# A change to a kernel

A Trainium2 kernel in raw Bass. Each change is traced through the code before it is run; then its result is given, and at the end why.

## The inputs

From the reference program:

~~~python
kernel_name = 'mk_gnn_resnorm_d1_gnn_r32_ecaa13'
_drawn_inputs = setup_inputs
def setup_inputs(seed: int=0):
    np.random.seed(seed)
    _w = jnp.asarray
    def _rec_inputs():
        import jax
        import jax.numpy as jnp
        _gk = jax.random.key(seed)
        x = -7.329e-05 + 0.9999 * jax.random.normal(jax.random.fold_in(_gk, 1), (50000, 512), jnp.float32)
        _s = jax.random.randint(jax.random.fold_in(_gk, 2), (12500,), 0, 50000, jnp.int32)
        _d = jax.random.randint(jax.random.fold_in(_gk, 3), (12500,), 0, 50000, jnp.int32)
        _loop = jnp.arange(50000, dtype=jnp.int32)
        src = jnp.concatenate([_s, _d, _loop])
        dst = jnp.concatenate([_d, _s, _loop])
        _o = jnp.argsort(dst, stable=True)
        src = src[_o]
        dst = dst[_o]
        return (x, src, dst)
    x, src, dst = _rec_inputs()
    def _L0_gnn_setup():
        import jax, jax.numpy as jnp
        import numpy as np
        N = 3125
        E = 25000
        D_IN = 512
        D_OUT = 512
        EPS = 1e-05
        key = jax.random.key(seed)
        k = jax.random.split(key, 7)
        x = jax.random.normal(k[0], (N, D_IN), dtype=jnp.float32)
        edge_index = jax.random.randint(k[1], (2, E), 0, N, dtype=jnp.int64)
        W_l = jax.random.normal(k[2], (D_OUT, D_IN), dtype=jnp.float32) * 0.02
        b_l = jnp.zeros((D_OUT,), dtype=jnp.float32)
        W_r = jax.random.normal(k[3], (D_OUT, D_IN), dtype=jnp.float32) * 0.02
        gamma = jnp.ones((D_OUT,), dtype=jnp.float32)
        beta = jnp.zeros((D_OUT,), dtype=jnp.float32)
        return {'x': x, 'edge_index': edge_index, 'W_l': W_l, 'b_l': b_l, 'W_r': W_r, 'gamma': gamma, 'beta': beta}
    _L0_gnn_all = _L0_gnn_setup()
    _L0_gnn_in = {k: v for k, v in _L0_gnn_all.items() if k in ('W_l', 'b_l', 'W_r', 'gamma', 'beta')}
    del _L0_gnn_all
    return {'x': x, 'src': src, 'dst': dst, 'L0_gnn_W_l': _L0_gnn_in['W_l'], 'L0_gnn_b_l': _L0_gnn_in['b_l'], 'L0_gnn_W_r': _L0_gnn_in['W_r'], 'L0_gnn_gamma': _L0_gnn_in['gamma'], 'L0_gnn_beta': _L0_gnn_in['beta']}
def setup_inputs(seed=0):
    import zlib
    import numpy as np
    out = dict(_drawn_inputs(seed))
    spreads = {'L0_gnn_b_l': (0.0, 0.1), 'L0_gnn_gamma': (1.0, 0.2), 'L0_gnn_beta': (0.0, 0.1)}
    factors = {}
    for name, (base, spread) in spreads.items():
        noise = np.random.default_rng([zlib.crc32(name.encode()), seed]).standard_normal(out[name].shape)
        drawn = base * np.exp(spread * noise) if base else spread * noise
        out[name] = jnp.asarray(drawn.astype(out[name].dtype))
    for name, factor in factors.items():
        out[name] = (out[name] * factor).astype(out[name].dtype)
    return out
~~~

## The kernel

This version passes the check below. Parts that the changes do not touch are left out, as marked.

~~~python
from contextlib import ExitStack
import concourse.bass as bass
from concourse import mybir
ALU = mybir.AluOpType
ACT = mybir.ActivationFunctionType
AX = mybir.AxisListType
F32 = mybir.dt.float32
F32R = mybir.dt.float32r
BF16 = mybir.dt.bfloat16
I32 = mybir.dt.int32
U32 = mybir.dt.uint32
P = 128
TG = 5
GR = TG * P
PW = 2 * P
WIN = 10
HW = (6, 7)
HOTS = sum(HW)
H1 = WIN - HW[1]
FRONT = 8
MIDDLE = 4
EARLY = 2
BEHIND = 1
REACH = 3
LAG = 3
HELD = 4
EMPTY = 1 << 16
EPS = 1e-5
NB2 = 9
def largest_divisor(n, most):
    return max(k for k in range(1, most + 1) if n % k == 0)
def kernel_body(
    nc, x, xT_whole, xT_part, src, dst, wT_l, b_l, wT_r, gamma, beta, out
):
    N, D = x.shape
    E = src.shape[0]
    KC = D // P
    G = N // GR
    LAST = N - G * GR
    U = G
    TILES = -(-N // P)
    LAST_ROWS = N - (TILES - 1) * P
    EB = largest_divisor(E, P)
    NB = E // EB
    BP = largest_divisor(NB, P)
    BC = NB // BP
    HALF = WIN // 2 * U
    assert D == KC * P and KC * P == 512 and 0 < LAST <= P and N + 2 * P < EMPTY and HALF <= 512
    assert G % 2 == 0 and (G - FRONT) % 2 == 0 and WIN * EB >= PW and G > FRONT + 8 and FRONT == MIDDLE + 4 and NB2 < G - 2
    CW = D + 8
    sum_dram = nc.dram_tensor("sum_scratch", (N, CW), F32).ap()
    mean_dram = nc.dram_tensor("mean_scratch", (N, D), F32).ap()
    h_dram = nc.dram_tensor("h_scratch", (N + 2 * P, D), F32).ap()
    def rows_in(g):
        return LAST if isinstance(g, int) and g == G else P
    def tiles_in(g):
        return 1 if isinstance(g, int) and g == G else TG
    def group_of(t, g):
        if isinstance(g, int) and g == G:
            return t[G * GR:N, :]
        return t[bass.ds(g * GR, GR), :].rearrange("(p t) f -> p t f", t=TG)
    def part_of(tile, g):
        return tile[0:LAST, 0, :] if isinstance(g, int) and g == G else tile
    def stored(g):
        return 8 * (g - g % 2) + 16
    with ExitStack() as ctx:
        def sem(name):
            return ctx.enter_context(nc.semaphore(name))
        def allocator(stack, side="left"):
            return lambda name, shape, dt: stack.enter_context(nc.sbuf_tensor(name, shape, dt, side=side))
        def ps(name):
            return ctx.enter_context(nc.psum_tensor(name, [P, 512], F32))
# ... lines 73 to 80 left out
        eps_c = sb("eps_c", [P, 1], F32)
# ... lines 82 to 118 left out
        before = s0("before", [BP, BC, U], BF16)
# ... lines 120 to 180 left out
        THERE, EARLY2, KEPT = 2, 3, 7
        hx = s2("hx", [P, NB2, 2, TG, D], F32)
        hb = [h_out[:, (G - 2) % 2], h_out[:, (G - 1) % 2], hx[:, 1, 0], *(hx[:, i, 0] for i in range(3, NB2))]
        xb = [hx[:, 0, 0], hx[:, 0, 1], hx[:, 1, 1], *(hx[:, i, 1] for i in range(3, NB2))]
        bn = [hb[NB2 - 1][:, i, :] for i in range(5)]
        sum2 = s2("sum2", [P, 4, 8], F32)
        ssq2 = s2("ssq2", [P, 4, 8], F32)
        nm2 = s2("nm2", [P, 4, 8], F32)
        sd2 = s2("sd2", [P, 4, 8], F32)
        rs2 = s2("rs2", [P, 4, 8], F32)
        nr2 = s2("nr2", [P, 4, 8], F32)
# ... lines 192 to 196 left out
        turn = [pe_, px, pz, psl, *pd]
        inverse = [p7[:, 8 * r:8 * r + 8] for r in range(4)]
        s_wl_in, s_wr_in, s_src, s_dst, s_vec = (sem(n) for n in (
            "wl_loaded", "wr_loaded", "src_loaded", "dst_loaded", "vec_loaded"))
# ... lines 201 to 244 left out
        s_x2 = [sem(f"x2_loaded{i}") for i in range(NB2)]
        s_os = [sem(f"out_stored{i}") for i in range(NB2)]
        s_mul, s_add, s_y, s_nm, s_q2, s_sd, s_rs, s_oa, s_od, s_on = (sem(n) for n in (
            "scaled", "shifted", "y_ready", "mean_ready", "squares2_ready", "deviation_ready", "offset_ready",
            "normalised_by_act", "inverse_ready", "normalised_by_dve"))
        block = ctx.enter_context(nc.Block())
        def lo_by_dve(g):
            return KC * g - KC * MIDDLE + KC + 1
        def turns():
            return range(-EARLY, G + LAG + 1)
        later = [(g, t) for g in range(FRONT, G + 1) for t in range(tiles_in(g))]
        def tiles_by(u):
            if u < 0:
                return TG * (u + EARLY + 1)
            if u >= U - REACH:
                return len(later)
            return TG * EARLY + (len(later) - HELD - TG * EARLY) * (u + 1) // (U - REACH)
        def tiles_at(u):
            return later[tiles_by(u - 1):tiles_by(u)]
        def lows(u, places):
            return lambda place: [g + 1 for i, (later_by, at) in enumerate(places) if at == place
                                  for n, (g, t) in enumerate(tiles_at(u - later_by)) if n == i and t == 2 and g < G]
        def pair_at(u):
            return u if 0 <= u < U else None
        def sums_of(g):
            return h_out[:, g % 2] if isinstance(g, int) and G - 2 <= g < G else hs[:, g % 2]
        def read_back(g):
            return s_sl_end[g - G + 2] if isinstance(g, int) and g >= G - 2 else s_sl[g % 2]
        def sums_at(u):
            return u - LAG if 0 <= u - LAG <= G else None
        def squares_of(g):
            return {G - 2: hs[:, (G - 1) % 2], G - 1: acc2}.get(g, sums_of(g)) if isinstance(g, int) else sums_of(g)
        def group_at(k):
            return k + (G - THERE if k < THERE else -THERE if k < G else 0)
        def loads_of(k):
            i = k % NB2
            return 16 * (k // NB2) + (0 if i < THERE else 16)
        def fine(k):
            return k < 1 or k >= G - 1
        def pieces(k):
            return ((0, 2), (2, TG)) if k == G - 1 else ((0, tiles_in(k)),)
        def scales(k):
            return [(t, t + 1) for t in range(tiles_in(k))] if k < 2 or k >= G - 3 else [(0, tiles_in(k))]
        def scaled(k, t):
            return sum(len(scales(j)) for j in range(k)) + 1 + [a <= t < b for a, b in scales(k)].index(True)
        def means(k, t):
            return sum(tiles_in(j) if fine(j) else 1 for j in range(k)) + 1 + (t if fine(k) else 0)
        def by_vector(k):
            return k in (G - 2, G)
        def by_act(k):
            return sum(tiles_in(j) for j in range(k + 1) if not by_vector(j))
        def piece_of(t, k, a, b):
            return group_of(t, group_at(k))[:, a:b, :] if k < G else group_of(t, k)
        def piece(tile, k, a, b):
            return tile[:, a:b, :] if k < G else part_of(tile, k)
        @block.sync
        def _(sp):
            def load_xT(g):
                b = g % 2 if isinstance(g, int) else None
                sp.dma_start(raw[:, b, :, 0:LAST] if g == G else raw[:, b],
                             xT_part if g == G else xT_whole[g]).then_inc(s_xt[b], 16)
# ... lines 306 to 310 left out
            def blocks(first, pattern):
                return bass.AP(dst.tensor, first * EB - 1, [*pattern, [1, wide]])
# ... lines 313 to 319 left out
            with nc.allow_non_contiguous_dma(reason="three short vectors, to each partition"):
                for m, v in enumerate((b_l, gamma, beta)):
                    sp.dma_start(vec_b[:, m], v.rearrange("(o f) -> o f", o=1).to_broadcast([P, D])).then_inc(s_vec, 16)
            sp.wait_ge(s_fz, 1)
            for h in range(2):
                sp.dma_start(h_dram[N + h * P:N + h * P + P, :], scale_b[:]).then_inc(s_fzd, 16)
            def after_group(g, b):
                if not isinstance(g, int) or g + 2 <= G:
                    sp.wait_ge(s_dm, TG * g + TG)
                    if isinstance(g, int) and g + 2 == G:
                        sp.dma_start(raw[:, b, :, 0:LAST], xT_part).then_inc(s_xt[b], 16)
                    else:
                        sp.dma_start(raw[:, b], xT_whole[g + 2]).then_inc(s_xt[b], 16)
                sp.wait_ge(s_ev, TG * g + tiles_in(g))
                sp.dma_start(group_of(h_dram, g), part_of(h_out[:, b], g)).then_inc(s_st[b], 16)
            for g in range(FRONT):
                after_group(g, g % 2)
            def load_sums(g):
                b = g % 2
                sp.wait_ge(s_st[b], stored(g))
                last = min(g + BEHIND, U - 1)
                for h in range(2):
                    for v in (last - 1, last):
                        sp.wait_ge(s_sc[h][v % 2], 16 * (v // 2) + 16)
                if G - 2 <= g < G:
                    sp.wait_ge(s_st[0], stored(G))
                    sp.wait_ge(s_st[1], stored(G - 1))
                elif g >= 2:
                    sp.wait_ge(s_a2, g - 1 if g < G else G - 3)
                sp.dma_start(part_of(sums_of(g), g), group_of(h_dram, g)).then_inc(read_back(g), 16)
            def load2_h(k):
                i = k % NB2
                if k < THERE:
                    return
                if k >= NB2:
                    sp.wait_ge(s_os[i], 16 * (k // NB2))
                for a, b in pieces(k):
                    sp.dma_start(piece(hb[i], k, a, b), piece_of(h_dram, k, a, b)).then_inc(s_h2[i] if a == 0 else s_h2e, 16)
            def load2_x(k):
                i = k % NB2
                sp.dma_start(part_of(xb[i], k), group_of(x, group_at(k))).then_inc(s_x2[i], 16)
            def load2(first, end):
                for k in range(first, end):
                    load2_h(k)
                    load2_x(k)
            sp.wait_ge(s_flag, 1)
            with sp.If(sp.value_load(left_over[0:1, 0:1], min_val=0, max_val=1) > 0):
                with sp.Fori(0, (G - FRONT) // 2 - 1) as q:
                    for b in range(2):
                        after_group(2 * q + (FRONT + b), b)
                for g in range(G - 2, G + 1):
                    after_group(g, g % 2)
                sp.wait_ge(s_zero, 1)
                with sp.Fori(0, TILES - 1) as d:
# ... lines 374 to 386 left out
                def mean_tile(d, n):
                    rows = bass.ds(d * P, n)
                    sp.dma_start(e_sum[0:n, :], sum_dram[rows, :]).then_inc(s_ml, 16)
                    sp.wait_ge(s_mm, d + 1)
                    sp.dma_start(mean_dram[rows, :], e_x[0:n, 0:D]).then_inc(s_ms, 16)
                    sp.wait_ge(s_ms, 16 * d + 16)
                    sp.sem_inc(s_mnext, 1)
# ... lines 394 to 399 left out
                def correct(g):
                    sp.dma_start(part_of(hs[:, 0], g), group_of(mean_dram, g)).then_inc(s_c[0], 16)
                    sp.dma_start(part_of(hs[:, 1], g), group_of(x, g)).then_inc(s_c[0], 16)
                    sp.dma_start(part_of(h_out[:, 0], g), group_of(h_dram, g)).then_inc(s_c[0], 16)
                    sp.wait_ge(s_c[6], TG * g + tiles_in(g))
                    sp.dma_start(group_of(h_dram, g), part_of(h_out[:, 0], g)).then_inc(s_c[7], 16)
                    sp.wait_ge(s_c[7], 16 * g + 16)
                    sp.sem_inc(s_mnext, 1)
                    sp.wait_ge(s_c[9], g + 1)
                    sp.sem_inc(s_mnext, 1)
# ... lines 410 to 412 left out
                sp.wait_ge(s_done, 1)
                for k in range(THERE):
                    sp.dma_start(hb[k], group_of(h_dram, group_at(k))).then_inc(read_back(group_at(k)), 16)
                load2(0, KEPT)
            with sp.Else():
                for u in turns():
                    for g, t in tiles_at(u):
                        if t == tiles_in(g) - 1:
                            after_group(g, g % 2)
                    if u == U - REACH:
                        sp.wait_ge(s_dm, TG * G + 1)
                        load2(0, THERE)
                    if sums_at(u + 1) is not None:
                        load_sums(sums_at(u + 1))
                    if u == U - 1:
                        sp.wait_ge(s_ge, 16 * U)
                        for h in range(2):
                            sp.wait_ge(s_gn[h], 16 * U)
                            sp.wait_ge(s_gf[h], 16 * U)
                        load2(THERE, EARLY2)
                sp.wait_ge(s_z, 2 * U)
                load2(EARLY2, KEPT)
# ... lines 435 to 438 left out
            def store2(k):
                i = k % NB2
                for a, b in pieces(k):
                    if by_vector(k):
                        sp.wait_ge(s_on, 1 + (k == G) * TG + b - 1)
                    else:
                        sp.wait_ge(s_oa, by_act(k) - tiles_in(k) + b)
                    sp.dma_start(piece_of(out, k, a, b), piece(hb[i], k, a, b)).then_inc(s_os[i], 16)
            for k in range(G + 1):
                store2(k)
# ... lines 449 to 454 left out
            for i in range(NB2):
                sp.wait_ge(s_os[i], 16 * sum(len(pieces(k)) for k in range(i, G + 1, NB2)))
        @block.tensor
        def _(pe):
# ... lines 459 to 478 left out
            def sum_blocks():
                pe.wait_ge(s_const, 2)
                pe.wait_ge(s_tot, 1)
                pe.matmul(psl[0:BP, 0:BC], tri[0:BP, 0:BP], tot_b[:], start=True, stop=False)
                for s in range(1, BC):
                    last = pe.matmul(psl[0:BP, s:BC], ones_b[0:BP, 0:BP], tot_b[:, 0:BC - s], start=False, stop=s == BC - 1)
                last.then_inc(s_base, 1)
            def find_first():
                pe.wait_ge(s_before, 1)
                for c in range(BC):
                    last = pe.matmul(p6[:, 0:U], ones_b[0:BP, :], before[:, c, :], start=c == 0, stop=c == BC - 1)
                last.then_inc(s_first, 1)
# ... lines 491 to 504 left out
            def half(t, j):
                return t[0:EB, j * WIN // 2:(j + 1) * WIN // 2, :].rearrange("p w u -> p (w u)")
            def rank_slots():
                pe.wait_ge(s_slot0, 1)
                pe.wait_ge(s_got, 14)
                for j in range(2):
                    last = pe.matmul(banks[0][j][0:EB, 0:HALF], tri[0:EB, 0:EB], half(b2["slot"], j), start=True, stop=True)
                last.then_inc(s_rank, 1)
            def rank_extras():
                pe.wait_ge(s_member, 1)
                for j in range(2):
                    pe.matmul(banks[1][j][0:EB, 0:HALF], tri[0:EB, 0:EB], half(b2["member"], j), start=True, stop=False)
                    last = pe.matmul(banks[1][j][0:EB, 0:HALF], ones_b[0:EB, 0:EB], half(b2["sofar"], j),
                                     start=False, stop=True)
                last.then_inc(s_xrank, 1)
            def sum_cover():
                pe.wait_ge(s_cov, 1)
                pe.matmul(p6[0:1, 0:1], cov[0:EB, 0:1], ones_ff[0:EB, 0:1], start=True, stop=False)
                pe.matmul(p6[0:1, 0:1], qs[0:BP, :], ones_ff[0:BP, 0:1], start=False, stop=True).then_inc(s_covs, 1)
# ... lines 524 to 536 left out
            def fill_slots(u):
                pe.wait_ge(s_hot, u + 1)
                pe.wait_ge(s_ct, u + 1)
                for h in range(2):
                    for i in range(HW[h]):
                        pe.matmul(psl[:, 8 * h:8 * h + 6], hot[0:EB, HW[0] * h + i, :], vals[0:EB, i + H1 * h, u, :],
                                  start=i == 0, stop=i == HW[h] - 1)
                for w in range(WIN):
                    last = pe.matmul(psl[:, 16:20], hotx[0:EB, w, :], valsx[0:EB, w, u, :], start=w == 0, stop=w == WIN - 1)
                last.then_inc(s_slot, 1)
            def spread_extras(u, h):
                if h == 0:
                    pe.wait_ge(s_xel, u + 1)
                    pe.wait_ge(s_spread, u + 1)
                if u > 0:
                    pe.wait_ge(s_d, 2 * u + h - 1)
                to = spread[:, h * P:(h + 1) * P]
                pe.matmul(spread_to[h][:], to, xe_hi[:], start=True, stop=False)
                pe.matmul(spread_to[h][:], to, xe_lo[:], start=False, stop=True).then_inc(s_e, 1)
            def transpose_difference(u, h):
                pe.wait_ge(s_d, 2 * u + h + 1)
                if u > 0:
                    pe.wait_ge(s_dl, 2 * u + h - 1)
                    if h == 0:
                        pe.wait_ge(s_ze, 2 * u)
                for kc in range(KC):
                    last = pe.transpose(turned[h][:, kc * P:(kc + 1) * P], dd[:, h, kc * P:(kc + 1) * P], ident[:])
                last.then_inc(s_x, 1)
            def times_wl(out_bank, n, h=0):
                for kc in range(KC):
                    hi, lo = dT_hi[h][:, kc, 0:n], dT_lo[h][:, kc, 0:n]
                    pe.matmul(out_bank[0:n, :], hi, wl["hi"][:, kc, :], start=kc == 0, stop=False)
                    pe.matmul(out_bank[0:n, :], hi, wl["lo"][:, kc, :], start=False, stop=False)
                    last = pe.matmul(out_bank[0:n, :], lo, wl["hi"][:, kc, :], start=False, stop=kc == KC - 1)
                return last
            def correction(u, h):
                if 2 * u + h == 0:
                    pe.wait_ge(s_wll, KC)
                pe.wait_ge(s_dl, 2 * u + h + 1)
                if h == 0 and u > 0:
                    pe.wait_ge(s_ze, 2 * u - 1)
                times_wl(z_to[h], P, h).then_inc(s_z, 1)
            def sum_columns(m, acc, tiles):
                for t in tiles:
                    last = pe.matmul(pd[m][:], ones_ff[:], acc[:, t, :], start=t == 1, stop=t == 0)
                return last
# ... lines 583 to 620 left out
                    def plain(i):
                        for g, t in tiles[i:i + 1]:
                            product(g, g % 2, t)
# ... lines 624 to 646 left out
                def last_squares(g, t):
                    n = rows_in(g)
                    return pe.matmul(pd[1][:], ones_ff[0:n, :], squares_of(g)[0:n, t, :], start=False, stop=g == G)
# ... lines 650 to 663 left out
        def _(act):
            def x_high(g, b, kc):
                n = LAST if isinstance(g, int) and g == G else GR
                if kc == 0:
                    act.wait_ge(s_xt[b], 8 * (g - b) + 16)
                    if not isinstance(g, int) or g >= 2:
                        act.wait_ge(s_dm, TG * g - TG)
                act.activation(x_hi[:, b, kc, 0:n], raw[:, b, kc, 0:n], ACT.Copy).then_inc(s_xh, 1)
            def copy_h(g, b, t):
                n = rows_in(g)
                act.wait_ge(s_dm, TG * g + t + 1)
                if t == 0 and (not isinstance(g, int) or g >= 2):
                    act.wait_ge(s_st[b], 8 * (g - b))
                act.activation(h_out[0:n, b, t, :], pd[(b + t) % 2][0:n, :], ACT.Copy).then_inc(s_ev, 1)
            def copy_window(a):
                if a == 0:
                    act.wait_ge(s_cast, 1)
                act.wait_ge(s_win, 2 * a + 2)
                for j in range(2):
                    act.activation(got[0:EB, a, j * WIN // 2:(j + 1) * WIN // 2, :].rearrange("p w u -> p (w u)"),
                                   banks[a % 3][j][0:EB, 0:HALF], ACT.Copy).then_inc(s_got, 1)
# ... lines 685 to 702 left out
            def extras_high(u):
                act.wait_ge(s_ge, 16 * u + 16)
                if u > 0:
                    act.wait_ge(s_e, 2 * u)
                act.activation(xe_hi[:], xe[:], ACT.Copy).then_inc(s_xeh, 1)
            def difference_high(u, h):
                act.wait_ge(s_x, 2 * u + h + 1)
                if u > 0:
                    act.wait_ge(s_z, 2 * u + h - 1)
                act.activation(dT_hi[h][:].rearrange("p c r -> p (c r)"), turned[h][:], ACT.Copy).then_inc(s_dh, 1)
            def copy_z(u, h):
                act.wait_ge(s_z, 2 * u + h + 1)
                act.wait_ge(s_wgt, u + 1)
                if u > 1:
                    act.wait_ge(s_sc[h][u % 2], 16 * (u // 2))
                act.activation(zz[:, u % 2, h, :], z_to[h][:], ACT.Copy, scale=wgt[:, u % 4, h:h + 1]).then_inc(s_ze, 1)
            def square(g, t):
                n = rows_in(g)
                if t == 0:
                    act.wait_ge(s_a1, g + 1)
                    if g == G - 2:
                        act.wait_ge(s_q0, 1)
                act.activation(squares_of(g)[0:n, t, :], sums_of(g)[0:n, t, :], ACT.Square).then_inc(s_sq, 1)
            act.wait_ge(s_flag, 1)
            with act.If(act.value_load(left_over[0:1, 0:1], min_val=0, max_val=1) > 0):
# ... lines 728 to 733 left out
                for g in range(G - 2, G + 1):
                    for t in range(tiles_in(g)):
                        copy_h(g, g % 2, t)
                        if t < KC and g < G:
                            x_high(g + 1, (g + 1) % 2, t)
                def correct(g):
                    for t in range(tiles_in(g)):
                        n = rows_in(g)
                        act.wait_ge(s_c[2], TG * g + t + 1)
                        if t > 0 or not isinstance(g, int):
                            act.wait_ge(s_c[5], TG * g + t)
                        act.activation(dT_hi[0][:, :, 0:n], px[:].rearrange("p (c r) -> p c r", c=KC)[:, :, 0:n],
                                       ACT.Copy).then_inc(s_c[3], 1)
                    act.wait_ge(s_c[6], TG * g + tiles_in(g))
                    act.activation(part_of(hs[:, 1], g), part_of(h_out[:, 0], g), ACT.Square).then_inc(s_c[8], 1)
                with act.Fori(0, G) as g:
                    correct(g)
                correct(G)
            with act.Else():
                for u in turns():
                    a, s, sp_ = pair_at(u), sums_at(u), sums_at(u - 1)
                    tiles = tiles_at(u)
                    def plain(ts):
                        for g, t in ts:
                            copy_h(g, g % 2, t)
                            if t in (1, 2) and g < G:
                                for kc in (2 * t - 2, 2 * t - 1):
                                    x_high(g + 1, (g + 1) % 2, kc)
                    if pair_at(u - 1) is not None:
                        copy_z(u - 1, 1)
                    if sp_ is not None:
                        for t in range(3, tiles_in(sp_)):
                            square(sp_, t)
                    plain(tiles[0:2])
                    if a is not None:
                        difference_high(a, 0)
                    plain(tiles[2:3])
                    if a is not None:
                        difference_high(a, 1)
                    plain(tiles[3:4])
                    if pair_at(u + 1) is not None:
                        extras_high(u + 1)
                    if a is not None:
                        copy_z(a, 0)
                    plain(tiles[4:])
                    if s is not None:
                        for t in range(min(3, tiles_in(s))):
                            square(s, t)
            act.activation(dump[:, 0:1], eps_c[:], ACT.Sqrt)
            act.wait_ge(s_b0, 1)
            act.activation(bn[1], pd[0][:], ACT.Square, scale=1.0 / N).then_inc(s_b2, 1)
            act.wait_ge(s_b1, 2)
            act.activation(bn[3], bn[2], ACT.Sqrt, bias=eps_c[:]).then_inc(s_b2, 1)
            def means2(k, a, b):
                n, r = rows_in(k), k % 4
                act.wait_ge(s_y, TG * k + b)
                act.activation(nm2[0:n, r, a:b], sum2[0:n, r, a:b], ACT.Copy, scale=-1.0 / D).then_inc(s_nm, 1)
            def squares2(k):
                i, n = k % NB2, rows_in(k)
                if not fine(k):
                    means2(k, 0, tiles_in(k))
                for t in range(tiles_in(k)):
                    if fine(k):
                        means2(k, t, t + 1)
                    act.wait_ge(s_nm, means(k, t))
                    act.activation(hb[i][0:n, t, :], xb[i][0:n, t, :], ACT.Square, bias=nm2[0:n, k % 4, t:t + 1],
                                   accum_out=ssq2[0:n, k % 4, t:t + 1]).then_inc(s_q2, 1)
                act.wait_ge(s_q2, TG * k + tiles_in(k))
                act.activation(sd2[0:n, k % 4, 0:tiles_in(k)], ssq2[0:n, k % 4, 0:tiles_in(k)], ACT.Sqrt,
                               bias=eps_c[0:n], scale=1.0 / D).then_inc(s_sd, 1)
            def normalise(k):
                i, n = k % NB2, rows_in(k)
                act.wait_ge(s_rs, k + 1)
                for t in range(tiles_in(k)):
                    act.activation(hb[i][0:n, t, :], xb[i][0:n, t, :], ACT.Identity, bias=nr2[0:n, k % 4, t:t + 1],
                                   scale=rs2[0:n, k % 4, t:t + 1]).then_inc(s_oa, 1)
            for k in range(G + 1):
                squares2(k)
                if not by_vector(k):
                    normalise(k)
        @block.vector
        def _(dve):
            steps = {s_pv: 0, s_gv: 0, s_is: 0}
            def link(ins, s=s_pv):
                steps[s] += 1
                ins.then_inc(s, 1)
                dve.wait_ge(s, steps[s])
            def x_low(g, b, kc):
                n = LAST if isinstance(g, int) and g == G else GR
                dve.wait_ge(s_xh, KC * g + kc + 1)
                dve.tensor_tensor(x_lo[:, b, kc, 0:n], raw[:, b, kc, 0:n], x_hi[:, b, kc, 0:n].bitcast(F32),
                                  ALU.subtract).then_inc(s_xld, 1)
            def x_lows_of(g):
                for kc in range(KC):
                    x_low(g, g % 2, kc)
            dve.memset(dst_i[0:1, 0, 0:1].bitcast(F32), -1.0)
            dve.memset(dst_i[:, BC - 1, EB + 1:EB + 2].bitcast(F32), 1.0).then_inc(s_pad, 1)
            dve.sem_inc(s_xld, 1)
            dve.memset(eps_c[:], EPS)
            dve.memset(scale_b[:], 0.0).then_inc(s_fz, 1)
            dve.memset(valsx[:, :, :, 3:4], 0.0)
# ... lines 835 to 837 left out
            def low_weights(kc):
                dve.wait_ge(s_wch, kc + 1)
                dve.tensor_tensor(wc["lo"][:, kc, :], w_raw[:, 1, kc, :], wc["hi"][:, kc, :].bitcast(F32),
                                  ALU.subtract).then_inc(s_wcl, 1)
# ... lines 842 to 892 left out
            def each(t):
                return t[a].unsqueeze(1).to_broadcast([EB, WIN, U])
# ... lines 895 to 958 left out
            def one_hots(u):
                if u > 0:
                    dve.wait_ge(s_slot, u)
                dve.tensor_tensor(hot[a], iota_b[a].unsqueeze(1).to_broadcast([EB, HOTS, P]),
                                  rel[a, u].unsqueeze(2).to_broadcast([EB, HOTS, P]), ALU.is_equal)
                dve.tensor_tensor(hotx[a], iota1_b[a].unsqueeze(1).to_broadcast([EB, WIN, P]),
                                  xr[a, u].unsqueeze(2).to_broadcast([EB, WIN, P]), ALU.is_equal).then_inc(s_hot, 1)
            def indices(u):
# ... lines 967 to 977 left out
                dve.tensor_scalar(gi[:, k, :], idxf[:].rearrange("p a b -> p (a b)"), float(EMPTY), None, ALU.add)
                dve.scalar_tensor_tensor(si[:, k, :], idxf[:, 0:2, 0], float(EMPTY), dump[:], ALU.add, ALU.min).then_inc(s_idx, 1)
                link(dve.tensor_scalar(cmax[:], cnt[:], 1.0, None, ALU.max), s_is)
                link(dve.reciprocal(inv[:], cmax[:]), s_is)
                dve.scalar_tensor_tensor(wgt[:, k, :], cnt[:], 1.0, inv[:], ALU.min, ALU.mult).then_inc(s_wgt, 1)
            def begin(u, h):
                dve.wait_ge(s_gn[h], 16 * u + 16)
                dve.wait_ge(s_gf[h], 16 * u + 16)
                dve.wait_ge(s_wgt, u + 1)
                b = u % 2
                dve.scalar_tensor_tensor(xf[:, b, h, :], xn[:, h, :], ndeg[:, u % 4, h:h + 1], xf[:, b, h, :],
                                         ALU.mult, ALU.add).then_inc(s_t, 1)
            def extras_low(u):
                dve.wait_ge(s_xeh, u + 1)
                dve.tensor_tensor(xe_lo[:], xe[:], xe_hi[:].bitcast(F32), ALU.subtract).then_inc(s_xel, 1)
                if u > 0:
                    dve.wait_ge(s_e, 2 * u)
                dve.tensor_scalar(spread[:], iota1_f[:], ct[:, u % 4, 17:18], None, ALU.is_equal).then_inc(s_spread, 1)
            def difference(u, h):
                dve.wait_ge(s_e, 2 * u + h + 1)
                dve.wait_ge(s_t, 2 * u + h + 1)
                if u > 0:
                    dve.wait_ge(s_x, 2 * u + h - 1)
                dve.tensor_tensor(dd[:, h, :], spread_to[h][:], xf[:, u % 2, h, :], ALU.add).then_inc(s_d, 1)
            def difference_low(u, h):
                dve.wait_ge(s_dh, 2 * u + h + 1)
                if u > 0:
                    dve.wait_ge(s_z, 2 * u + h - 1)
                dve.tensor_tensor(dT_lo[h][:].rearrange("p c r -> p (c r)"), turned[h][:],
                                  dT_hi[h][:].rearrange("p c r -> p (c r)").bitcast(F32), ALU.subtract).then_inc(s_dl, 1)
            def take_sums(g):
                n, t = rows_in(g), tiles_in(g)
                dve.wait_ge(read_back(g), stored(g) if g < G - 2 else 16)
                dve.wait_ge(s_clear, 1)
                if g > 0:
                    dve.wait_ge(s_a1, g)
                dve.tensor_tensor(acc1[0:n, 0:t], acc1[0:n, 0:t], sums_of(g)[0:n, 0:t], ALU.add).then_inc(s_a1, 1)
            def take_squares(g):
                n, t = rows_in(g), tiles_in(g)
                dve.wait_ge(s_sq, TG * g + t)
                if g > 0:
                    dve.wait_ge(s_a2, g)
                dve.tensor_tensor(acc2[0:n, 0:t], acc2[0:n, 0:t], sums_of(g)[0:n, 0:t], ALU.add).then_inc(s_a2, 1)
            dve.wait_ge(s_flag, 1)
            with dve.If(dve.value_load(left_over[0:1, 0:1], min_val=0, max_val=1) > 0):
# ... lines 1023 to 1050 left out
                def mean_tile(d, n):
                    dve.wait_ge(s_ml, 16 * d + 16)
                    dve.tensor_scalar(e_count[0:n], e_sum[0:n, D:D + 1], 1.0, None, ALU.max).then_inc(s_mc, 1)
                    dve.wait_ge(s_mc, 2 * d + 1)
                    dve.reciprocal(e_count[0:n], e_count[0:n]).then_inc(s_mc, 1)
                    dve.wait_ge(s_mc, 2 * d + 2)
                    dve.tensor_scalar(e_x[0:n, 0:D], e_sum[0:n, 0:D], e_count[0:n], None, ALU.mult).then_inc(s_mm, 1)
# ... lines 1058 to 1060 left out
                def correct(g):
# ... lines 1062 to 1065 left out
                    for t in range(tiles):
# ... lines 1067 to 1070 left out
                        dve.tensor_tensor(h_out[0:m, 0, t, :], pz[0:m, :], h_out[0:m, 0, t, :], ALU.add).then_inc(s_c[6], 1)
                    dve.wait_ge(s_c[6], TG * g + tiles)
                    dve.tensor_tensor(acc1[0:m, 0:tiles], acc1[0:m, 0:tiles], h_out[0:m, 0, 0:tiles], ALU.add)
                    dve.wait_ge(s_c[8], g + 1)
                    dve.tensor_tensor(acc2[0:m, 0:tiles], acc2[0:m, 0:tiles], hs[0:m, 1, 0:tiles], ALU.add).then_inc(s_c[9], 1)
                    dve.wait_ge(s_c[9], g + 1)
                with dve.Fori(0, G) as g:
# ... lines 1078 to 1080 left out
            with dve.Else():
                for u in turns():
                    p = pair_at(u)
                    low = lows(u, ((0, 1), (0, 2), (0, 3), (0, 4), (1, 0)))
                    def x_lows(place):
                        for g in low(place):
                            for kc in range(KC):
                                x_low(g, g % 2, kc)
# ... lines 1089 to 1097 left out
                    x_lows(1)
                    if u < U and sums_at(u - 1) is not None:
                        take_squares(sums_at(u - 1))
                    if p is not None:
# ... lines 1102 to 1140 left out
            dve.wait_ge(s_b2, 2)
            link(dve.reciprocal(bn[4], bn[3]))
            dve.tensor_tensor(bn[1], vec_b[:, 0], bn[0], ALU.subtract)
            link(dve.tensor_tensor(scale_b[:], bn[4], vec_b[:, 1], ALU.mult))
            dve.sem_inc(s_scale, 1)
            link(dve.tensor_tensor(bn[1], bn[1], scale_b[:], ALU.mult))
            link(dve.tensor_tensor(p6[:], bn[1], vec_b[:, 2], ALU.add))
            dve.sem_inc(s_bnr, 1)
            def shift(k, t):
                i, n, m = k % NB2, rows_in(k), TG * k + t
                dve.wait_ge(s_mul, scaled(k, t))
                if m >= len(turn):
                    dve.wait_ge(s_y, m - len(turn) + 1)
                dve.tensor_tensor(turn[m % len(turn)][0:n, :], hb[i][0:n, t, :], p6[0:n, :], ALU.add).then_inc(s_add, 1)
            def sum_y(k, t):
                i, n, m = k % NB2, rows_in(k), TG * k + t
                dve.wait_ge(s_add, m + 1)
                dve.scalar_tensor_tensor(xb[i][0:n, t, :], turn[m % len(turn)][0:n, :], 0.0, xb[i][0:n, t, :],
                                         ALU.max, ALU.add, accum_out=sum2[0:n, k % 4, t:t + 1]).then_inc(s_y, 1)
            def invert(k):
                n, r, t = rows_in(k), k % 4, tiles_in(k)
                dve.wait_ge(s_sd, k + 1)
                dve.reciprocal(inverse[r][0:n, 0:t], sd2[0:n, r, 0:t]).then_inc(s_od, 1)
                dve.reciprocal(rs2[0:n, r, 0:t], sd2[0:n, r, 0:t])
                dve.wait_ge(s_od, k + 1)
                dve.tensor_tensor(nr2[0:n, r, 0:t], nm2[0:n, r, 0:t], inverse[r][0:n, 0:t], ALU.mult).then_inc(s_rs, 1)
            def normalise(k):
                i, n = k % NB2, rows_in(k)
                dve.wait_ge(s_rs, k + 1)
                for t in range(tiles_in(k)):
                    dve.tensor_scalar(hb[i][0:n, t, :], xb[i][0:n, t, :], nm2[0:n, k % 4, t:t + 1], rs2[0:n, k % 4, t:t + 1],
                                      ALU.add, ALU.mult).then_inc(s_on, 1)
            for k in range(G + 1):
                tiles = tiles_in(k)
                dve.wait_ge(s_x2[k % NB2], 16 * (k // NB2) + 16)
                if k >= 4:
                    dve.wait_ge(s_oa, TG * (k - 3))
                shift(k, 0)
                for t in range(tiles):
                    if t + 1 < tiles:
                        shift(k, t + 1)
                    sum_y(k, t)
                    if t == min(1, tiles - 1) and k >= 2 and not by_vector(k - 1):
                        invert(k - 1)
                if k == 0:
                    invert(0)
                if k >= 1 and by_vector(k - 1):
                    invert(k - 1)
                    normalise(k - 1)
            invert(G)
            normalise(G)
        @block.gpsimd
        def _(pool):
            def number(t, pattern, base, channel):
                return pool.iota(t, pattern, base=base, channel_multiplier=channel, allow_small_or_imprecise_dtypes=True)
            pool.memset(ident[:], 0.0)
            pool.memset(tri[:], 1.0)
            pool.memset(ones_ff[:], 1.0)
            pool.memset(ones_b[:], 1.0).then_inc(s_pool0, 1)
            pool.wait_ge(s_pool0, 1)
            pool.affine_select(out=ident[:], in_=ident[:], compare_op=ALU.not_equal, fill=1.0, base=0,
                               pattern=[[-1, P]], channel_multiplier=1).then_inc(s_const, 1)
            pool.affine_select(out=tri[:], in_=tri[:], compare_op=ALU.is_gt, fill=0.0, base=0,
                               pattern=[[1, P]], channel_multiplier=-1)
            number(d256[:], [[PW, U]], 0, 0)
            number(d256_1[:], [[PW, U]], 1, 0)
            number(d640[:], [[GR, U]], 0, 0)
            number(block_id[:], [[BP, BC], [-1, WIN]], 0, 1)
# ... lines 1209 to 1212 left out
            def x_low(g, b, kc):
                n = LAST if isinstance(g, int) and g == G else GR
                pool.wait_ge(s_xh, KC * g + kc + 1)
                pool.tensor_tensor(x_lo[:, b, kc, 0:n], raw[:, b, kc, 0:n],
                                   x_hi[:, b, kc, 0:n].bitcast(F32), ALU.subtract).then_inc(s_xlp, 1)
# ... lines 1218 to 1232 left out
            def indexed(out, table, of, index, scatter=False):
                by = bass.IndirectOffsetOnAxis(ap=index, axis=0)
                return pool.indirect_dma_start(out=table if scatter else out, out_offset=by if scatter else None,
                                               in_=out if scatter else table, in_offset=None if scatter else by,
                                               bounds_check=of - 1, oob_is_err=False)
# ... lines 1238 to 1252 left out
            with pool.Else():
# ... lines 1254 to 1270 left out
                def add_z(u, h):
                    pool.wait_ge(s_ze, 2 * u + h + 1)
                    if u > 0:
                        pool.wait_ge(s_sc[h][(u - 1) % 2], 16 * ((u - 1) // 2) + 16)
                    if u == 0 and h == 0:
                        pool.wait_ge(s_fzd, 32)
                    if h == 0:
                        for g in (u + REACH - 2, u + REACH - 1):
                            g = min(g, G if g % 2 == G % 2 else G - 1)
                            pool.wait_ge(s_st[g % 2], stored(g))
                    by = bass.IndirectOffsetOnAxis(ap=si[:, u % 4, h:h + 1], axis=0)
                    pool.indirect_dma_start(out=h_dram[:, :], out_offset=by, in_=zz[:, u % 2, h, :], in_offset=None,
                                            bounds_check=N + 2 * P - 1, oob_is_err=True,
                                            compute_op=ALU.add).then_inc(s_sc[h][u % 2], 16)
                for u in turns():
                    p = pair_at(u)
                    if pair_at(u + 1) is not None:
                        gather(u + 1, 0)
                        gather(u + 1, 1)
                    if pair_at(u - 1) is not None:
                        add_z(u - 1, 1)
                    if p is not None:
                        add_z(p, 0)
            pool.wait_ge(s_scale, 1)
            for k in range(G + 1):
                i, n = k % NB2, rows_in(k)
                for j, (a, b) in enumerate(scales(k)):
                    if k < THERE:
                        pool.wait_ge(read_back(group_at(k)), 16)
                    else:
                        pool.wait_ge(s_h2[i], loads_of(k))
                    if any(0 < p[0] < b for p in pieces(k)):
                        pool.wait_ge(s_h2e, 16)
                    pool.tensor_tensor(hb[i][0:n, a:b], hb[i][0:n, a:b],
                                       scale_b[0:n].unsqueeze(1).to_broadcast([n, b - a, D]), ALU.mult).then_inc(s_mul, 1)
def kernel(**inputs):
    import numpy as np
    import concourse.bacc as bacc
    from concourse.bass_utils import run_bass_kernel_spmd
    x = inputs["x"]
    n, d = x.shape
    whole = n // GR * GR
    arrays = {
        "x": x,
        "xT_whole": x[:whole].reshape(n // GR, P, TG, d // P, P).transpose(0, 4, 3, 2, 1),
        "xT_part": x[whole:].reshape(n - whole, d // P, P).transpose(2, 1, 0),
        "src": inputs["src"],
        "dst": inputs["dst"],
        "wT_l": inputs["L0_gnn_W_l"].T,
        "b_l": inputs["L0_gnn_b_l"],
# ... lines 1321 to 1327 left out
    args = [nc.dram_tensor(name, a.shape, mybir.dt.from_np(a.dtype), kind="ExternalInput").ap()
            for name, a in arrays.items()]
    out = nc.dram_tensor("out", x.shape, F32, kind="ExternalOutput").ap()
# ... lines 1331 to 1333 left out
~~~

## The check

Each version is built for the chip and then run in the instruction-level simulator with its race detector on. The run must end, and the outputs must be finite and agree with the reference within bounds. A version can fail by a data race, a semaphore race, a deadlock, NaN or inf, wrong values, a read of memory that it has not written, or a refusal by the build. The simulator fills memory that was never written with NaN and refuses most reads of bytes that still belong to an earlier tile. The race detector takes semaphore waits and drains, with what follows from them, as order. Queue order serves between TensorE's matmuls and transposes, except in the row-tile case below; on another engine it does not order a compute instruction's write after an earlier compute instruction's read, whatever the distance. It also counts as data races, when nothing orders them, two engines on one PSUM bank and 32-partition quadrant, reads included; two matmuls from different row tiles of one tiling mode into one bank and quadrant; and two Pool instructions in which different Q7 cores both read or both write the same 16 partitions, the cores being counted from each operand's start partition. A wait on an engine's compute instruction covers its earlier compute instructions. Most reads of SBUF or PSUM bytes last written under another tensor's name are refused, padding included.

## Change 1, to the kernel above

~~~diff
--- before.py
+++ after.py
@@ -282,7 +282,11 @@
         def fine(k):
             return k < 1 or k >= G - 1
         def pieces(k):
-            return ((0, 2), (2, TG)) if k == G - 1 else ((0, tiles_in(k)),)
+            return ((0, 1), (1, 3), (3, TG)) if k == 0 else ((0, 2), (2, TG)) if k == G - 1 else ((0, tiles_in(k)),)
+        def passed(k, j):
+            return sum(len(pieces(m)) for m in range(k)) + j + 1
+        def stored2(k):
+            return 16 * sum(len(pieces(m)) for m in range(k % NB2, k, NB2))
         def scales(k):
             return [(t, t + 1) for t in range(tiles_in(k))] if k < 2 or k >= G - 3 else [(0, tiles_in(k))]
         def scaled(k, t):
@@ -352,7 +356,7 @@
                 if k < THERE:
                     return
                 if k >= NB2:
-                    sp.wait_ge(s_os[i], 16 * (k // NB2))
+                    sp.wait_ge(s_os[i], stored2(k))
                 for a, b in pieces(k):
                     sp.dma_start(piece(hb[i], k, a, b), piece_of(h_dram, k, a, b)).then_inc(s_h2[i] if a == 0 else s_h2e, 16)
             def load2_x(k):
@@ -792,25 +796,28 @@
                 i, n = k % NB2, rows_in(k)
                 if not fine(k):
                     means2(k, 0, tiles_in(k))
-                for t in range(tiles_in(k)):
-                    if fine(k):
-                        means2(k, t, t + 1)
-                    act.wait_ge(s_nm, means(k, t))
-                    act.activation(hb[i][0:n, t, :], xb[i][0:n, t, :], ACT.Square, bias=nm2[0:n, k % 4, t:t + 1],
-                                   accum_out=ssq2[0:n, k % 4, t:t + 1]).then_inc(s_q2, 1)
-                act.wait_ge(s_q2, TG * k + tiles_in(k))
-                act.activation(sd2[0:n, k % 4, 0:tiles_in(k)], ssq2[0:n, k % 4, 0:tiles_in(k)], ACT.Sqrt,
-                               bias=eps_c[0:n], scale=1.0 / D).then_inc(s_sd, 1)
-            def normalise(k):
+                for j, (a, b) in enumerate(pieces(k)):
+                    for t in range(a, b):
+                        if fine(k):
+                            means2(k, t, t + 1)
+                        act.wait_ge(s_nm, means(k, t))
+                        act.activation(hb[i][0:n, t, :], xb[i][0:n, t, :], ACT.Square, bias=nm2[0:n, k % 4, t:t + 1],
+                                       accum_out=ssq2[0:n, k % 4, t:t + 1]).then_inc(s_q2, 1)
+                    act.wait_ge(s_q2, TG * k + b)
+                    act.activation(sd2[0:n, k % 4, a:b], ssq2[0:n, k % 4, a:b], ACT.Sqrt, bias=eps_c[0:n],
+                                   scale=1.0 / D).then_inc(s_sd, 1)
+                    if j > 0:
+                        normalise(k, j - 1)
+            def normalise(k, j):
                 i, n = k % NB2, rows_in(k)
-                act.wait_ge(s_rs, k + 1)
-                for t in range(tiles_in(k)):
+                act.wait_ge(s_rs, passed(k, j))
+                for t in range(*pieces(k)[j]):
                     act.activation(hb[i][0:n, t, :], xb[i][0:n, t, :], ACT.Identity, bias=nr2[0:n, k % 4, t:t + 1],
                                    scale=rs2[0:n, k % 4, t:t + 1]).then_inc(s_oa, 1)
             for k in range(G + 1):
                 squares2(k)
                 if not by_vector(k):
-                    normalise(k)
+                    normalise(k, len(pieces(k)) - 1)
         @block.vector
         def _(dve):
             steps = {s_pv: 0, s_gv: 0, s_is: 0}
@@ -1157,16 +1164,19 @@
                 dve.wait_ge(s_add, m + 1)
                 dve.scalar_tensor_tensor(xb[i][0:n, t, :], turn[m % len(turn)][0:n, :], 0.0, xb[i][0:n, t, :],
                                          ALU.max, ALU.add, accum_out=sum2[0:n, k % 4, t:t + 1]).then_inc(s_y, 1)
-            def invert(k):
-                n, r, t = rows_in(k), k % 4, tiles_in(k)
-                dve.wait_ge(s_sd, k + 1)
-                dve.reciprocal(inverse[r][0:n, 0:t], sd2[0:n, r, 0:t]).then_inc(s_od, 1)
-                dve.reciprocal(rs2[0:n, r, 0:t], sd2[0:n, r, 0:t])
-                dve.wait_ge(s_od, k + 1)
-                dve.tensor_tensor(nr2[0:n, r, 0:t], nm2[0:n, r, 0:t], inverse[r][0:n, 0:t], ALU.mult).then_inc(s_rs, 1)
+            def invert(k, j):
+                n, r = rows_in(k), k % 4
+                a, b = pieces(k)[j]
+                dve.wait_ge(s_sd, passed(k, j))
+                dve.reciprocal(inverse[r][0:n, a:b], sd2[0:n, r, a:b]).then_inc(s_od, 1)
+                dve.reciprocal(rs2[0:n, r, a:b], sd2[0:n, r, a:b])
+                dve.wait_ge(s_od, passed(k, j))
+                dve.tensor_tensor(nr2[0:n, r, a:b], nm2[0:n, r, a:b], inverse[r][0:n, a:b], ALU.mult).then_inc(s_rs, 1)
+            def invert_last(k):
+                invert(k, len(pieces(k)) - 1)
             def normalise(k):
                 i, n = k % NB2, rows_in(k)
-                dve.wait_ge(s_rs, k + 1)
+                dve.wait_ge(s_rs, passed(k, 0))
                 for t in range(tiles_in(k)):
                     dve.tensor_scalar(hb[i][0:n, t, :], xb[i][0:n, t, :], nm2[0:n, k % 4, t:t + 1], rs2[0:n, k % 4, t:t + 1],
                                       ALU.add, ALU.mult).then_inc(s_on, 1)
@@ -1181,13 +1191,16 @@
                         shift(k, t + 1)
                     sum_y(k, t)
                     if t == min(1, tiles - 1) and k >= 2 and not by_vector(k - 1):
-                        invert(k - 1)
+                        invert_last(k - 1)
+                    for j, (_, b) in enumerate(pieces(k)):
+                        if t == b:
+                            invert(k, j)
                 if k == 0:
-                    invert(0)
+                    invert_last(0)
                 if k >= 1 and by_vector(k - 1):
-                    invert(k - 1)
+                    invert_last(k - 1)
                     normalise(k - 1)
-            invert(G)
+            invert_last(G)
             normalise(G)
         @block.gpsimd
         def _(pool):
@@ -1299,7 +1312,7 @@
                         pool.wait_ge(read_back(group_at(k)), 16)
                     else:
                         pool.wait_ge(s_h2[i], loads_of(k))
-                    if any(0 < p[0] < b for p in pieces(k)):
+                    if k >= THERE and any(0 < p[0] < b for p in pieces(k)):
                         pool.wait_ge(s_h2e, 16)
                     pool.tensor_tensor(hb[i][0:n, a:b], hb[i][0:n, a:b],
                                        scale_b[0:n].unsqueeze(1).to_broadcast([n, b - a, D]), ALU.mult).then_inc(s_mul, 1)
~~~

### Trace

1. The diff, in order.
- `pieces(0)` becomes (0,1),(1,3),(3,5). New `passed(k, j)` numbers the pieces and new `stored2(k)` counts stores.
- `load2_h` waits for `stored2(k)` on `s_os[i]`.
- ACT `squares2` runs piece by piece: one Sqrt into `sd2[..., a:b]` and one `s_sd` increment each, with `normalise(k, j - 1)` between; `normalise` takes a piece and waits `s_rs` by `passed`.
- DVE `invert(k, j)` works on columns a:b of `inverse` (bank `p7`), `rs2`, `nr2`; its `s_sd` and `s_od` waits use `passed`. `invert_last` is new, and DVE `normalise` waits `passed(k, 0)`.
- The DVE loop gains `if t == b: invert(k, j)`.
- Pool's `s_h2e` wait gets `k >= THERE`.

2. Constants. N = 50000 and GR = 640, so G = 78 and LAST = 80. k runs 0..78. `by_vector` holds for 76 and 78. Three pieces at k = 0, two at k = 77 ((0,2),(2,5)), one elsewhere. `passed` gives 1, 2, 3 for k = 0; 4 for k = 1; 78 for k = 75; 79 for k = 76; 80 and 81 for k = 77; 82 for k = 78.

3. Stores and reloads. Does the SP accounting follow three stores at k = 0? `store2(0)` loops over `pieces(0)` and adds 48 to `s_os[0]`. `load2_h(9)` waits `stored2(9)` = 16·len(pieces(0)) = 48, and `load2_h(18)` waits 48 + 16 = 64. For slot 1, `stored2(10)` = 16, equal to the old 16·(10//9). The final wait already sums `len(pieces(k))`. The `s_oa` thresholds at k = 0 are 5 − 5 + b = 1, 3, 5, and ACT normalises tiles in rising order. The count matches. The lines that call `load2` during the store loop are left out.

4. Pool's guard. For k = 0, scale (1,2) satisfies 0 < 1 < 2, which without the guard would ask for `s_h2e` 16, and that increment comes only from k = 77's second load. `load2_h` returns for k < 2, so no such load exists for k = 0, and the guard skips the wait. For k = 77 the guard is true and the old behaviour stays.

5. First trip, k = 0. Can ACT and DVE block each other?
- DVE does `shift(0,0)`, `shift(0,1)`, `sum_y(0,0)`; no piece ends at t = 0.
- At t = 1 it does `shift(0,2)`, `sum_y(0,1)`, then `invert(0,0)` waiting `s_sd` ≥ 1. ACT needs only `s_y` ≥ 1 and `s_q2` ≥ 1 for that Sqrt, so it comes. `s_od` goes to 1, the wait is 1, `s_rs` becomes 1.
- ACT's second piece needs `s_y` ≥ 3, met by t = 2; `s_sd` becomes 2, then `normalise(0,0)` waits `s_rs` ≥ 1, already there.
- At t = 3 `invert(0,1)` waits `s_sd` ≥ 2 and takes `s_od` to 2. After the loop `invert_last(0)` waits 3 on both.
ACT's third piece needs `s_y` ≥ 5, which precedes `invert_last(0)`. No cycle here.

6. Same-engine hazards at k = 0. DVE reads `inverse` after waiting on the reciprocal's own `s_od` increment, which orders the read; the Trainium skill's VectorE page says that the automatic DRAIN does not make a same-engine read after a write safe. `rs2` is written before the `nr2` instruction whose `s_rs` increment ACT awaits, and the check says that such a wait covers earlier instructions. `hb` tile 0 is overwritten by Identity after the Square; the `s_q2` wait stands between. Columns a:b of the pieces are disjoint. Operand kinds and engines are as before.

7. Middle trip, k = 40. `pieces(40)` is (0,5), and t never equals 5, so the new loop adds nothing. At t = 1 `invert_last(39)` waits `passed(39, 0)` = 3 + 38 + 1 = 42. By then `s_od` has had 3 + 38 increments and this call supplies the 42nd. `s_sd` likewise. Consistent.

8. Last trips. Do calls to `invert` still run in the order in which `passed` numbers them?
- k = 76, t = 1: `by_vector(75)` is false, so `invert_last(75)` runs. `s_od` and `s_rs` reach 78.
- k = 77, t = 1: the condition `not by_vector(k - 1)` is false since `by_vector(76)` holds, so 76 is not inverted here.
- k = 77, t = 2: the new loop meets b = 2 and calls `invert(77, 0)`. Its `dve.wait_ge(s_sd, 80)` is met: ACT did 76's Sqrt (79), does not normalise 76, and does the Sqrt of 77's first piece (80) after `s_y` for its tiles 0 and 1.
- Then `dve.reciprocal(inverse[...]).then_inc(s_od, 1)` takes `s_od` from 78 to 79.
- Then `dve.wait_ge(s_od, passed(77, 0))` asks for 80.

9. Who could supply the 80th increment of `s_od`? In the printed lines only the reciprocal in `invert`, on DVE. The missing one is `invert_last(76)`, which stands at the end of the k = 77 iteration, under `if k >= 1 and by_vector(k - 1)`, behind the blocked wait in DVE's own stream. In the old code `invert(76)` at that place preceded `invert(77)` at k = 78, so the order 77, 78 of the counts held. Now 77's first piece comes ahead of 76's only piece, and DVE waits for a later instruction of its own.

10. What stops with it. ACT, after its Sqrt for 77's second piece, needs `s_y` for tiles 3 and 4 of k = 77, of which `sum_y` has been issued only up to t = 2. SP's `store2(76)` waits `s_on`, raised only by DVE `normalise(76)`. Nothing outside DVE releases `s_od`.

11. Weighing. The k = 0 pieces, the store counts and the Pool guard close. The end does not: at k = 77, t = 2 DVE holds `s_od` at 79 and waits for 80 on every schedule. No earlier data or semaphore race follows from the printed lines. The forecast is a hang.

Verdict before the run: it deadlocks (chance of passing: 3 in 100).

### Result

The version deadlocked.

~~~text
DeadlockException: Deadlock detected!
simulate(): machine quiescent with 18 timeline(s) still parked — deadlock:
  core 0 I-1530: parked on SemWait { wait: SyncWait { sync_type: semaphore, id: 251, ant_name: Some("normalised_by_dve"), wait_mode: sem_ge_imm, wait_value: Some(5), wait_reg: None }, receive_overhead_ns: 0 }
  core 0 I-17802: parked on SemWait { wait: SyncWait { sync_type: semaphore, id: 244, ant_name: Some("y_ready"), wait_mode: sem_ge_imm, wait_value: Some(389), wait_reg: None }, receive_overhead_ns: 8 }
  core 0 I-25366: parked on SemWait { wait: SyncWait { sync_type: semaphore, id: 250, ant_name: Some("inverse_ready"), wait_mode: sem_ge_imm, wait_value: Some(80), wait_reg: None }, receive_overhead_ns: 7 }
[cut]
~~~

## Trying a fix

Steps 8 and 9 found it: `inverse_ready` parked at 80 is DVE in `invert(77, 0)`; `y_ready` 389 is ACT's `means2(77, 3, 4)`, and `normalised_by_dve` 5 is `store2(76)`. The repair must put 76's inversion ahead of 77's first piece, in the numbering of `passed`.

~~~diff
--- before.py
+++ after.py
@@ -1191,5 +1191,5 @@
                         shift(k, t + 1)
                     sum_y(k, t)
-                    if t == min(1, tiles - 1) and k >= 2 and not by_vector(k - 1):
+                    if t == min(1, tiles - 1) and k >= 2:
                         invert_last(k - 1)
                     for j, (_, b) in enumerate(pieces(k)):
@@ -1199,5 +1199,4 @@
                     invert_last(0)
                 if k >= 1 and by_vector(k - 1):
-                    invert_last(k - 1)
                     normalise(k - 1)
             invert_last(G)
~~~

At k = 77, t = 1 DVE now inverts 76, taking `s_od` to 79; the first piece at t = 2 supplies 80 and trip 78 supplies 81. ACT's Sqrt of 76 needs nothing later from DVE. The `s_oa` wait for 370 protects 73's `rs2` and `nr2` columns. `normalise(76)` still waits for `s_rs` 79. The remaining risk is a fault in left-out lines or the new first pieces, hidden until now; it looks small. Chance of passing: 90 in 100.

The patched version passed the check.

The run confirms that the order fault is gone and that no fault showed behind it; the patched version was not run on a chip. The patch cures the fault and keeps the pieces of change 1. It gives up the placing of 76's inversion after all five tiles of k = 77: DVE now waits for 76's Sqrt at t = 1. Calling `invert_last(76)` just before `invert(77, 0)` at t = 2 would also restore the order.

## Why change 1 failed

A wait inside a call, for a count of all the calls numbered up to it, needs the lower-numbered calls issued before it on that engine; the rule comes from the code, where `passed` numbers the pieces by k. Before the change one inversion per group kept it: 77 was inverted only at k = 78, after 76. A chip would likely hang too (not run): the Trainium skill's page on debugging hangs lists unsatisfiable semaphore waits as a cause.

The trace in hindsight. The forecast was right. Steps 8 and 9 decided it.

Step 10 is false in "after its Sqrt for 77's second piece": that Sqrt follows tiles 2 to 4, and ACT parks before it, at `s_y` ≥ 389 for tile 3. Its "raised only by DVE `normalise(76)`" is too narrow: DVE's `normalise(G)` raises `s_on` too, but it stands behind the same blocked wait.

Step 5 is false in "ACT needs only `s_y` ≥ 1 and `s_q2` ≥ 1": `s_nm` ≥ 1 is awaited as well, which ACT's own `means2` raises, so no cycle follows.

The patched version's pass settles, in the simulator, the doubts over the k = 0 pieces, `stored2` and Pool's guard, which it keeps. Step 3 noted left-out `load2` calls; the finding did not rest on them.

To carry over. When a change splits or moves calls whose semaphore thresholds come from a running count over k, list the calls in the order in which the engine issues them, special-cased groups near the end included, and check that each threshold can be reached without an increment that stands behind the wait, and that it counts the increment the wait is meant for.
